# Splitting the last MLP chunk into two half-width passes across TensorE, ScalarE and VectorE, with a per-tile final scale and add

A Trainium2 kernel in raw Bass, reviewed for correctness before it was run.

## The reference

~~~python
import numpy as np
import jax
import jax.numpy as jnp
def _softmax(x, axis=-1):
    return jax.nn.softmax(x, axis=axis)
def _gelu(x):
    return jax.nn.gelu(x, approximate=True)
def _silu(x):
    return jax.nn.silu(x)
def _sigmoid(x):
    return jax.nn.sigmoid(x)
def _layernorm(x, axis=-1, eps=1e-05):
    m = jnp.mean(x, axis=axis, keepdims=True)
    v = jnp.var(x, axis=axis, keepdims=True)
    return (x - m) / jnp.sqrt(v + eps)
def _scatter_add(tgt, idx, src, axis=0):
    return tgt.at[idx].add(src)
def _segment_sum(src, seg, n):
    return jax.ops.segment_sum(src, seg, n)
kernel_name = 'mk_flamingo_gated_d1_seqx_r4_55e778'
def setup_inputs(seed: int=0):
    np.random.seed(seed)
    _w = jnp.asarray
    def _rec_inputs():
        import jax
        import jax.numpy as jnp
        _rk = jax.random.key(seed)
        x = -0.000125 + 0.9999 * jax.random.normal(jax.random.fold_in(_rk, 1), (4, 512, 512), jnp.float32)
        _lenS = 512 - jax.random.randint(jax.random.fold_in(_rk, 7), (4,), 0, max(1, 512 // 4) + 1, jnp.int32)
        _lenS2 = 512 - jax.random.randint(jax.random.fold_in(_rk, 8), (4,), 0, max(1, 512 // 4) + 1, jnp.int32)
        itok_BxS_13_99985 = jax.random.randint(jax.random.fold_in(_rk, 11), (4, 512), 13, 99986, jnp.int32)
        _ctx_2048P = jax.random.normal(jax.random.fold_in(_rk, 12), (4, 16, 512), jnp.float32)
        _ctx_2048c = jax.random.dirichlet(jax.random.fold_in(_rk, 512), 0.3 * jnp.ones((16,), jnp.float32), (4, 512))
        _ctx_2048t = jnp.einsum('bsk,bkd->bsd', _ctx_2048c, _ctx_2048P)
        _ctx_2048t = _ctx_2048t * jax.lax.rsqrt(jnp.mean(jnp.square(_ctx_2048t)) + 1e-12) * 0.953939
        ctx_2048 = 6.82029e-06 + 0.0200006 * (_ctx_2048t + 0.3 * jax.random.normal(jax.random.fold_in(_rk, 612), (4, 512, 512), jnp.float32))
        _g = jax.random.normal(jax.random.fold_in(_rk, 9001), (2, 1), jnp.float32)
        _g = jnp.sign(_g) * jnp.maximum(jnp.abs(_g), 1.0) + (_g == 0) * 1.0
        g_xattn = _g[0]
        g_ffn = _g[1]
        return (x, itok_BxS_13_99985, ctx_2048, g_xattn, g_ffn)
    x, itok_BxS_13_99985, ctx_2048, g_xattn, g_ffn = _rec_inputs()
    def _L0_xattn_setup():
        import jax, jax.numpy as jnp
        import numpy as np
        B, S, D = (4, 1024, 512)
        E = 4
        F = 2048 // E
        VOCAB = 25000
        key = jax.random.key(seed)
        k1, k2, k3, k4, k5 = jax.random.split(key, 5)
        hidden_states = jax.random.normal(k1, (B, S, D), dtype=jnp.float32)
        token_ids = jax.random.randint(k2, (B, S), 0, VOCAB, dtype=jnp.int64)
        Wg = jax.random.normal(k3, (E, F, D), dtype=jnp.float32) * 0.02
        Wu = jax.random.normal(k4, (E, F, D), dtype=jnp.float32) * 0.02
        Wd = jax.random.normal(k5, (E, D, F), dtype=jnp.float32) * 0.02
        return {'hidden_states': hidden_states, 'token_ids': token_ids, 'Wg': Wg, 'Wu': Wu, 'Wd': Wd}
    _L0_xattn_all = _L0_xattn_setup()
    _L0_xattn_in = {k: v for k, v in _L0_xattn_all.items() if k in ()}
    del _L0_xattn_all
    def _L0_ffn_setup():
        import jax, jax.numpy as jnp
        import numpy as np
        HIDDEN = 512
        INTER = 1408
        B, S = (2, 512)
        def _ternary(key, shape):
            return jax.random.randint(key, shape, -1, 2).astype(jnp.float32)
        key = jax.random.key(seed)
        ks = jax.random.split(key, 7)
        x = jax.random.normal(ks[0], (B, S, HIDDEN), dtype=jnp.float32)
        gate_w = _ternary(ks[1], (INTER, HIDDEN))
        up_w = _ternary(ks[2], (INTER, HIDDEN))
        down_w = _ternary(ks[3], (HIDDEN, INTER))
        gate_s = jax.random.uniform(ks[4], (INTER,), minval=0.01, maxval=0.1, dtype=jnp.float32)
        up_s = jax.random.uniform(ks[5], (INTER,), minval=0.01, maxval=0.1, dtype=jnp.float32)
        down_s = jax.random.uniform(ks[6], (HIDDEN,), minval=0.01, maxval=0.1, dtype=jnp.float32)
        return {'x': x, 'gate_w': gate_w, 'up_w': up_w, 'down_w': down_w, 'gate_s': gate_s, 'up_s': up_s, 'down_s': down_s}
    _L0_ffn_all = _L0_ffn_setup()
    _L0_ffn_in = {k: v for k, v in _L0_ffn_all.items() if k in ('gate_w', 'up_w', 'down_w', 'gate_s', 'up_s', 'down_s')}
    del _L0_ffn_all
    return {'x': x, 'itok_BxS_13_99985': itok_BxS_13_99985, 'ctx_2048': ctx_2048, 'g_xattn': g_xattn, 'g_ffn': g_ffn, 'L0_ffn_gate_w': _L0_ffn_in['gate_w'], 'L0_ffn_up_w': _L0_ffn_in['up_w'], 'L0_ffn_down_w': _L0_ffn_in['down_w'], 'L0_ffn_gate_s': _L0_ffn_in['gate_s'], 'L0_ffn_up_s': _L0_ffn_in['up_s'], 'L0_ffn_down_s': _L0_ffn_in['down_s']}
def reference(x, itok_BxS_13_99985, ctx_2048, g_xattn, g_ffn, L0_ffn_gate_w, L0_ffn_up_w, L0_ffn_down_w, L0_ffn_gate_s, L0_ffn_up_s, L0_ffn_down_s):
    import jax
    import jax.numpy as jnp
    def _L0_xattn_ref(hidden_states, token_ids, Wg, Wu, Wd):
        import jax, jax.numpy as jnp
        import numpy as np
        B, S, D = (4, 1024, 512)
        E = 4
        F = 2048 // E
        VOCAB = 25000
        tokens_per_expert = VOCAB // E
        tid = jnp.clip(token_ids, 0, VOCAB - 1)
        expert_ids = jnp.minimum(tid // tokens_per_expert, E - 1)
        out = jnp.zeros_like(hidden_states)
        for e in range(E):
            g = jax.nn.silu(jnp.einsum('bsd,fd->bsf', hidden_states, Wg[e]))
            u = jnp.einsum('bsd,fd->bsf', hidden_states, Wu[e])
            y = jnp.einsum('bsf,df->bsd', g * u, Wd[e])
            out = jnp.where((expert_ids == e)[..., None], y, out)
        return out
    def _L0_ffn_ref(x, gate_w, up_w, down_w, gate_s, up_s, down_s):
        import jax, jax.numpy as jnp
        import numpy as np
        HIDDEN = 512
        INTER = 1408
        B, S = (2, 512)
        def _ternary(key, shape):
            return jax.random.randint(key, shape, -1, 2).astype(jnp.float32)
        b, s, h = x.shape
        xf = x.reshape(b * s, h)
        g = jnp.einsum('th,ih->ti', xf, gate_w) * gate_s
        u = jnp.einsum('th,ih->ti', xf, up_w) * up_s
        hdn = jax.nn.silu(g) * u
        out = jnp.einsum('ti,hi->th', hdn, down_w) * down_s
        return out.reshape(b, s, -1)
    x = x + jnp.tanh(g_xattn[0]) * _L0_xattn_ref(_layernorm(x, axis=-1), itok_BxS_13_99985, ctx_2048, ctx_2048, ctx_2048)
    x = x + jnp.tanh(g_ffn[0]) * _L0_ffn_ref(_layernorm(x, axis=-1), L0_ffn_gate_w, L0_ffn_up_w, L0_ffn_down_w, L0_ffn_gate_s, L0_ffn_up_s, L0_ffn_down_s)
    return x
_drawn_inputs = setup_inputs
def setup_inputs(seed=0):
    import zlib
    import numpy as np
    out = dict(_drawn_inputs(seed))
    spreads = {}
    factors = {}
    for name, (base, spread) in spreads.items():
        noise = np.random.default_rng([zlib.crc32(name.encode()), seed]).standard_normal(out[name].shape)
        drawn = base * np.exp(spread * noise) if base else spread * noise
        out[name] = jnp.asarray(drawn.astype(out[name].dtype))
    for name, factor in factors.items():
        out[name] = (out[name] * factor).astype(out[name].dtype)
    return out
~~~

## The kernel before

This version passed the check below.

Parts that the change does not touch are left out, as marked.

~~~python
from contextlib import ExitStack
import concourse.bass as bass
from concourse import mybir
from concourse.bass import ds
F32 = mybir.dt.float32
F32R = mybir.dt.float32r
FP16 = mybir.dt.float16
I32 = mybir.dt.int32
U32 = mybir.dt.uint32
ALU = mybir.AluOpType
ACT = mybir.ActivationFunctionType
AX = mybir.AxisListType.X
P = 128
TOKENS = 2048
D = 512
KC = D // P
EXPERTS = 4
VOCAB = 25000
PER_EXPERT = VOCAB // EXPERTS
TILES = TOKENS // P
STEPS = TILES + EXPERTS - 1
CT = TOKENS // P
INTER = 1408
IC = INTER // P
BLOCK = 4
BLOCKS = TILES // BLOCK
PIECE = INTER // 2
PIECES = 2 * KC * 2
RING = 6
ROWS = 8
POOL_LO = 5
POOL_LO_NEXT = 7
POOL_LO_LATE = 14
PACKED = 15
RAWS = 4
EPS = 1e-5
LO_BITS = (1 << 12) - 1
PASSES = [(0, 0), (1, 0), (0, 1)]
CTX_WORDS = EXPERTS * KC * 2 * D
XBUF_WORDS = BLOCK * 2 * D
PREP_AT = {5: 0, 6: 1, 7: 2, 8: 3}
# ... lines 42 to 47 left out
def build(nc, x, ids, ctxT, g_x, g_f, guT, dwT, gate_s, up_s, down_s, out):
    scratch = nc.dram_tensor("x1_rows", [2 * TOKENS + STEPS * P, D], F32).ap()
# ... lines 50 to 53 left out
    with ExitStack() as ctx:
        def sb(name, shape, dt):
            return ctx.enter_context(nc.sbuf_tensor(name, shape, dt))
        def psum(name):
            return ctx.enter_context(nc.psum_tensor(name, [P, D], F32))
        def sem(name):
            return ctx.enter_context(nc.semaphore(name))
# ... lines 61 to 148 left out
        xt_ps, ht_ps = bank[6], bank[7]
        def hslot(c):
            return hp[2 if c == IC - 1 else c % 2]
        def halves(b, c):
            if isinstance(b, int) and (b, c) == (BLOCKS - 1, IC - 1):
                return slice(0, D // 2), slice(D // 2, D)
            return slice(0, D),
        def xbuf(b):
            base = CTX_WORDS - XBUF_WORDS * (b % 2)
            return work[:, ds(base, XBUF_WORDS)]
# ... lines 159 to 165 left out
        def ctx_w(e, c, s):
            return work[:, ds(e * (KC * 2 * D) + (c * 2 + s) * D, D)]
        def down_w(c, s):
            return work[:, (c * 2 + s) * D:(c * 2 + s + 1) * D]
        names = """ids_in small_in consts route_pe route_sb route_step tables_ready
# ... lines 171 to 176 left out
        S = {n: sem(n) for n in names}
# ... lines 178 to 189 left out
        def _(sp):
# ... lines 191 to 194 left out
            for s, src in enumerate((gate_s, up_s)):
                sp.dma_start(gs[:, s, :], src).then_inc(S["small_in"], 16)
            sp.wait_ge(S["table_loaded"], 1)
            for s, src in enumerate((g_x, g_f)):
                sp.dma_start(gg[:, s:s + 1], src.partition_broadcast(P)).then_inc(S["small_in"], 16)
            sp.dma_start(dsb[:, :], down_s.partition_broadcast(P)).then_inc(S["small_in"], 16)
            def piece_at(q):
                return sp.snap(q % RAWS), sp.snap(q // 2), sp.snap(q % 2), sp.snap(q - RAWS + 1), sp.snap(16 * q)
            def piece(at, row, half_):
                sp.dma_start(raw[:, ds(at, 1), :], gu_v[:, ds(row, 1), ds(half_, 1), :])\
                  .then_inc(S["piece_landed"], 16)
# ... lines 206 to 240 left out
            load_rows(0)
            for c in range(IC):
                if c < 4:
                    sp.wait_ge(S["stored"], 16 * (TILES + c))
                else:
                    sp.wait_ge(S["down_lo"], c - 3)
                sp.dma_start(rows[:, down_slot(c), :], dw_v[c]).then_inc(down_landed[c % 4], 16)
            sp.wait_ge(S["down_lo"], IC)
            load_rows(1)
            for b in range(2, BLOCKS):
                sp.wait_ge(S["out_stored"], 16 * BLOCK * (b - 1))
                load_rows(b)
            sp.wait_ge(S["out_stored"], 16 * BLOCK * (BLOCKS - 1))
            for t in range(BLOCK):
                sp.wait_ge(last_stored[t], 16)
        @block.gpsimd
        def _(pool):
# ... lines 258 to 297 left out
            for k in range(5):
# ... lines 299 to 306 left out
                if k == 2:
                    for n in range(POOL_LO_LATE, EXPERTS * KC):
                        ctx_lo(pool, n)
                    inverse_std(1)
# ... lines 311 to 314 left out
            pool.wait_ge(S["tables_ready"], 2)
            pool.wait_ge(S["rows_ready"], 1)
            store(ring_slot(0), sidx[:, 0:1])
            with pool.Fori(0, 2) as i:
                for j in range(RING):
                    k = 2 + RING * i + j
# ... lines 321 to 327 left out
                    gather(ring_slot(2 + j + 4), inow[:, 0:1])
                    pool.wait_ge(S["rows_ready"], k)
                    hold(pool)
                    store(ring_slot(2 + j - 1), inow[:, 1:2])
            for k in range(14, STEPS + 1):
# ... lines 333 to 340 left out
                pool.wait_ge(S["stored"], 16 * (k - 1))
                pool.wait_ge(S["rows_ready"], k)
                store(ring_slot(k - 1), sidx[:, k - 1:k])
            pool.wait_ge(S["oidx_ready"], 1)
            for b in range(BLOCKS):
                if b + 1 < BLOCKS:
                    for t in range(BLOCK):
                        inverse_std(STEPS + BLOCK * (b + 1) + t)
                for u in range(BLOCK):
                    n, t = BLOCK * b + u, (u + 2) % BLOCK
                    pool.wait_ge(S["rows_ready"], STEPS + n + 1)
                    if b + 1 < BLOCKS:
                        if n:
                            pool.wait_ge(S["out_stored"], 16 * n)
# ... lines 355 to 361 left out
        def _(act):
            act.wait_ge(S["consts"], 1)
            act.activation(gg[:, 0:1], half[:, :], ACT.Silu).then_inc(S["table_loaded"], 1)
            for e in range(EXPERTS):
                act.wait_ge(ctx_landed[e], 16)
                for c in range(KC):
                    act.activation(ctx_w(e, c, 0), ctx_in[:, e, c, :], ACT.Copy).then_inc(S["ctx_hi"], 1)
            act.wait_ge(S["small_in"], 16 * 5)
            act.activation(tg[:, :], gg[:, :], ACT.Tanh).then_inc(S["gates_ready"], 1)
            def x_hi(m, b, u, turned=xt_ps):
                act.wait_ge(S["xt_done"], m + 1)
                act.activation(xpart(b, u, 0), turned[:, :], ACT.Copy).then_inc(S["xhi_ready"], 1)
            def h_hi(k, last=False):
                act.wait_ge(S["ht_done"], k + 1)
                act.activation(hpart(0, last), ht_ps[:, :], ACT.Copy).then_inc(S["hhi_ready"], 1)
            def silu(k):
                act.wait_ge(S["z_done"], k + 1)
                act.activation(sh[:, :], z_ps[:, :], ACT.Silu).then_inc(S["silu_ready"], 1)
            def piece_hi(q):
                act.wait_ge(S["piece_landed"], 16 * (q + 1))
                act.activation(wgu[:, ds(q // 2, 1), 0, ds(q % 2 * PIECE, PIECE)],
                               raw[:, ds(q % RAWS, 1), :], ACT.Copy).then_inc(S["piece_hi"], 1)
            def piece_sum(q):
                act.wait_ge(S["piece_lo"], q + 1)
                act.activation(junk[:, :], wgu[:, ds(q // 2, 1), 1, ds(q % 2 * PIECE, PIECE)].bitcast(F32),
                               ACT.Abs, accum_out=lo_sums[:, ds(q, 1)]).then_inc(S["sums_done"], 1)
            x_hi(0, 0, 0)
            silu(0)
            x_hi(1, 0, 0)
            with act.Fori(1, PIECES + 1) as k:
                h_hi(k - 1)
                piece_hi(k - 1)
                silu(k)
                x_hi(k + 1, 0, 0)
                piece_sum(k - 1)
            h_hi(16)
            silu(17)
            x_hi(18, 0, 0)
            h_hi(17)
            x_hi(19, 0, 2, bank[2])
            x_hi(20, 0, 3, bank[3])
            silu(18)
            x_hi(21, 0, 0, bank[4])
            act.wait_ge(S["y_done"], STEPS - 1)
            x_hi(22, 0, 1, bank[5])
            h_hi(18, last=True)
            def down_hi(c):
                act.wait_ge(down_landed[c % 4], 16 * (c // 4 + 1))
                act.activation(down_w(c, 0), rows[:, down_slot(c), :], ACT.Copy).then_inc(S["down_hi"], 1)
            def chunk(b, c):
                n = STEPS + IC * b + c
                act.wait_ge(S["z_done"], n + 1)
                act.wait_ge(S["hlo_ready"], n)
                act.activation(sh[:, :], g_ps[:, :], ACT.Silu, scale=gs[:, 0, c:c + 1])\
                   .then_inc(S["silu_ready"], 1)
                for i, part in enumerate(halves(b, c)):
                    act.wait_ge(S["h_ready"], n + 1 + i)
                    act.activation(hslot(c)[:, 0, part], sh[:, part], ACT.Copy)\
                       .then_inc(S["hhi_ready"], 1)
            def mlp_block(b, first=False, last=False):
                for c in range(IC):
                    chunk(b, c)
                    if first:
                        for d in range(3 * c, min(3 * c + 3, IC)):
                            down_hi(d)
                    if c - 1 in PREP_AT and not last:
                        t = PREP_AT[c - 1]
                        x_hi(STEPS + BLOCK * (b + 1) + t, b + 1, (t + 2) % BLOCK)
            mlp_block(0, first=True)
            with act.Fori(1, BLOCKS - 1) as b:
                mlp_block(b)
            mlp_block(BLOCKS - 1, last=True)
        @block.vector
        def _(dve):
            steps = [0]
            def then(ins):
                steps[0] += 1
                ins.then_inc(S["route_step"], 1)
                dve.wait_ge(S["route_step"], steps[0])
            dve.memset(at_least[:, 0, :], 1.0)
            dve.memset(at_least[:, EXPERTS, :], 0.0)
            dve.memset(ones_f[:, :], 1.0)
            dve.wait_ge(S["ids_in"], 16)
            then(dve.tensor_copy(ids_f[:, :], ids_i[:, :]))
            for e in range(1, EXPERTS):
                ins = dve.tensor_scalar(at_least[:, e, :], ids_f[:, :], float(PER_EXPERT * e), None,
                                        ALU.is_ge)
            then(ins)
            then(dve.tensor_tensor(of[:, :, :], at_least[:, 0:EXPERTS, :], at_least[:, 1:EXPERTS + 1, :],
                                   ALU.subtract))
            dve.tensor_tensor_scan(seen[:, :, :].rearrange("p e c -> p (e c)"), ones_f[:, :],
                                   of[:, :, :].rearrange("p e c -> p (e c)"), 0.0, ALU.mult, ALU.add)
            then(dve.tensor_reduce(here[:, :], of[:, :, :], AX, ALU.add))
            dve.tensor_copy(here16[:, :], here[:, :]).then_inc(S["route_sb"], 1)
            dve.wait_ge(S["route_pe"], 1)
            then(dve.tensor_copy(before[:, :, :].rearrange("p a e -> p (a e)"), bank[2][:, 0:2 * EXPERTS]))
            then(dve.tensor_scalar(pad_i[:, :], before[:, 1, :], float(P - 1), None, ALU.add))
            then(dve.tensor_scalar(pad_i[:, :], pad_i[:, :], -P, None, ALU.bitwise_and))
            then(dve.tensor_copy(pad[:, :], pad_i[:, :]))
            dve.tensor_tensor_scan(pad_end[:, :], ones_f[:, 0:EXPERTS], pad[:, :], 0.0, ALU.mult, ALU.add)
            then(dve.tensor_tensor_scan(end[:, :], ones_f[:, 0:EXPERTS], before[:, 1, :], 0.0,
                                        ALU.mult, ALU.add))
            pad_start, start, offset, prior, first, gap = small
            dve.tensor_tensor(pad_start[:, :], pad_end[:, :], pad[:, :], ALU.subtract)
            dve.tensor_tensor(start[:, :], end[:, :], before[:, 1, :], ALU.subtract)
            then(dve.tensor_tensor(prior[:, :], seen[:, :, CT - 1], here[:, :], ALU.subtract))
            dve.tensor_tensor(gap[:, :], pad_start[:, :], start[:, :], ALU.subtract)
            then(dve.tensor_tensor(offset[:, :], before[:, 0, :], pad_start[:, :], ALU.add))
            then(dve.scalar_tensor_tensor(out=first[:, :], in0=offset[:, :], scalar=-1.0,
                                          in1=prior[:, :], op0=ALU.add, op1=ALU.subtract))
            def by_token(a):
                return a[:, :].unsqueeze(2).to_broadcast([P, EXPERTS, CT])
            then(dve.tensor_tensor(pos[0][:, :, :], seen[:, :, :], by_token(first), ALU.add))
            dve.tensor_tensor(pos[1][:, :, :], pos[0][:, :, :], of[:, :, :], ALU.mult)
            then(dve.tensor_tensor(pos[2][:, :, :], of[:, :, :], by_token(gap), ALU.mult))
            dve.tensor_reduce(slot[:, :], pos[1][:, :, :].rearrange("p e c -> p c e"), AX, ALU.add)
            then(dve.tensor_reduce(shift[:, :], pos[2][:, :, :].rearrange("p e c -> p c e"), AX, ALU.add))
            dve.tensor_copy(place_i[:, 0, :], slot[:, :])
            then(dve.tensor_tensor(rank[:, :], slot[:, :], shift[:, :], ALU.subtract))
# ... lines 481 to 493 left out
            dve.tensor_tensor(is_high[:, :, 2, :], is_high[:, :, 0, :], per(rank[:, :], STEPS), ALU.mult)
            for c in (slice(0, CT // 2), slice(CT // 2, CT)):
                dve.tensor_tensor(is_low[0][:, c, :], per(low[:, 0, :], P)[:, c, :], across(P)[:, c, :],
                                  ALU.is_equal).then_inc(S["route_sb"], 1)
            dve.tensor_scalar(owner[:, 0, :], tile_at[:, :], pad_end[0:1, 0:1], None, ALU.is_ge)
            then(dve.tensor_scalar(owner[:, 1, :], tile_at[:, :], pad_end[0:1, 1:2], None, ALU.is_ge))
            then(dve.tensor_tensor(owner[:, 0, :], owner[:, 0, :], owner[:, 1, :], ALU.add))
            then(dve.scalar_tensor_tensor(out=owner[:, 2, :], in0=tile_at[:, :],
                                          scalar=pad_end[0:1, 2:3], in1=owner[:, 0, :],
                                          op0=ALU.is_ge, op1=ALU.add))
            dve.wait_ge(S["route_pe"], 2)
            dve.tensor_copy(gidx[:, :], bank[3][:, STEPS:2 * STEPS]).then_inc(S["tables_ready"], 1)
            dve.tensor_scalar(owner[:, 3, :], tile_at[:, :], pad_end[0:1, 3:4], None, ALU.is_ge)
            then(dve.tensor_copy(table[:, :, :].rearrange("p a k -> p (a k)"), bank[3][:, 0:3 * STEPS]))
            dve.tensor_copy(tiles[:, :, :], owner[:, 2:4, :])
            then(dve.tensor_scalar(empty[:, 0, :], table[:, 0, :], -1.0, 1.0, ALU.mult, ALU.add))
            for i in range(2):
                dve.tensor_tensor(shifted[:, i, :], tiles[:, 0, 1 - i:1 - i + PACKED], shifts[:, :],
                                  ALU.logical_shift_left)
            then(dve.tensor_tensor(empty[:, 1, :], empty[:, 0, :], dump[:, :], ALU.mult))
            dve.tensor_tensor(sidx[:, :], empty[:, 1, :], table[:, 2, :], ALU.add)\
               .then_inc(S["tables_ready"], 1)
            dve.tensor_reduce(packed[:, :], shifted[:, :, :], AX, ALU.bitwise_xor)\
# ... lines 517 to 520 left out
            def stats(m, at):
# ... lines 522 to 525 left out
                dve.wait_ge(S["bn_mv"], m + 1)
                dve.tensor_scalar(ve[:, 0:1], mv[:, 0, 1:2], EPS, None, ALU.add)\
                   .then_inc(S["var_ready"], 1)
            def norm(m, at):
# ... lines 530 to 533 left out
            def first_stats(t):
# ... lines 535 to 540 left out
                dve.wait_ge(S["bn_mv"], m + 2)
                dve.tensor_scalar(ve[:, 1 + t:3 + t], mv[:, 1 + t:3 + t, 1], EPS, None, ALU.add)\
                   .then_inc(S["var_ready"], 2)
            def first_norm(t):
# ... lines 545 to 557 left out
            def hidden(k):
                dve.wait_ge(S["silu_ready"], k + 1)
                dve.tensor_tensor(sh[:, :], z_ps[:, :], sh[:, :], ALU.mult).then_inc(S["h_ready"], 1)
            def h_lo(k, last=False):
                dve.wait_ge(S["hhi_ready"], k + 1)
                dve.tensor_tensor(hpart(1, last), ht_ps[:, :], hpart(0, last).bitcast(F32), ALU.subtract)\
                   .then_inc(S["hlo_ready"], 1)
            def update(k):
                at = ring_slot(k)
                dve.wait_ge(S["y_done"], k + 1)
                dve.scalar_tensor_tensor(out=rows[:, ds(at, 1), :], in0=y_ps[:, :].unsqueeze(1),
                                         scalar=tg[:, 0:1], in1=rows[:, ds(at, 1), :],
                                         op0=ALU.mult, op1=ALU.add).then_inc(S["rows_ready"], 1)
            def piece_lo(q):
                dve.wait_ge(S["piece_hi"], q + 1)
                at = ds(q % 2 * PIECE, PIECE)
                dve.tensor_tensor(wgu[:, ds(q // 2, 1), 1, at], raw[:, ds(q % RAWS, 1), :],
                                  wgu[:, ds(q // 2, 1), 0, at].bitcast(F32), ALU.subtract)\
                   .then_inc(S["piece_lo"], 1)
            def check(c):
# ... lines 578 to 614 left out
            dve.wait_ge(S["gates_ready"], 1)
            with dve.Fori(1, IC + 1) as k:
                step(k)
                check(k - 1)
            dve.wait_ge(S["route_pe"], 3)
            dve.tensor_copy(oidx[:, :], bank[4][:, 0:TILES]).then_inc(S["oidx_ready"], 1)
            dve.wait_ge(S["bits_done"], IC + 1)
            dve.tensor_reduce(loose[:, 1:2], low_bits, AX, ALU.max).then_inc(S["loose_step"], 1)
            with dve.Fori(IC + 1, PIECES + 1) as k:
                step(k)
            h_lo(16)
# ... lines 626 to 631 left out
            first_norm(0)
            first_norm(1)
            dve.wait_ge(S["sums_done"], PIECES)
            dve.tensor_reduce(loose[:, 0:1], lo_sums[:, :], AX, ALU.add).then_inc(S["loose_step"], 1)
            update(16)
            dve.wait_ge(S["loose_step"], 2)
            dve.tensor_tensor(loose[:, 2:3], loose[:, 0:1], loose[:, 1:2], ALU.add)\
               .then_inc(S["loose_step"], 1)
            h_lo(17)
            dve.wait_ge(S["loose_step"], 3)
            dve.tensor_scalar(loose[:, 3:4], loose[:, 2:3], 0.0, None, ALU.not_equal)\
               .then_inc(S["loose_ready"], 1)
            x_lo(19, 0, 2, bank[2])
            dve.wait_ge(S["rows_b"], 16)
            first_stats(2)
            x_lo(20, 0, 3, bank[3])
            first_norm(2)
            first_norm(3)
            hidden(18)
            dve.wait_ge(S["loose_counted"], 1)
            dve.tensor_scalar(flag[:, :], ht_ps[0:1, 0:1], 0.0, None, ALU.is_lt)\
               .then_inc(S["flag_ready"], 1)
            x_lo(21, 0, 0, bank[4])
            x_lo(22, 0, 1, bank[5])
            update(17)
            h_lo(18, last=True)
            update(18)
            def down_lo(c):
                dve.wait_ge(S["down_hi"], c + 1)
                dve.tensor_tensor(down_w(c, 1), rows[:, down_slot(c), :], down_w(c, 0).bitcast(F32),
                                  ALU.subtract).then_inc(S["down_lo"], 1)
            def chunk(b, c):
                n = STEPS + IC * b + c
                dve.wait_ge(S["silu_ready"], n + 1)
                dve.wait_ge(S["u_done"], n - STEPS + 1)
                for part in halves(b, c):
                    dve.scalar_tensor_tensor(out=sh[:, part], in0=u_ps[:, part],
                                             scalar=gs[:, 1, c:c + 1], in1=sh[:, part],
                                             op0=ALU.mult, op1=ALU.mult).then_inc(S["h_ready"], 1)
                for i, part in enumerate(halves(b, c)):
                    dve.wait_ge(S["hhi_ready"], n + 1 + i)
                    dve.tensor_tensor(hslot(c)[:, 1, part], sh[:, part],
                                      hslot(c)[:, 0, part].bitcast(F32), ALU.subtract)\
                       .then_inc(S["hlo_ready"], 1)
            def prepare(b, t):
                m = STEPS + BLOCK * b + t
                at = row_slot(b, t)
                if t == 0:
                    dve.wait_ge(S["rows_a"], 16 * (b + 1))
                if t == 2:
                    dve.wait_ge(S["rows_b"], 16 * (b + 1))
                stats(m, at)
                norm(m, at)
            def scale(b, u):
                n = BLOCK * b + u
                buf = (tmp, xn)[u % 2]
                dve.wait_ge(S["acc_done"], n + 1)
                if u >= 2:
                    dve.wait_ge(S["rows_ready"], STEPS + n - 1)
                dve.tensor_tensor(buf[:, :].unsqueeze(1), acc_ps[u][:, :].unsqueeze(1),
                                  dsb[:, :].unsqueeze(1), ALU.mult).then_inc(S["scaled"], 1)
            def add(b, u):
                at = row_slot(b, (u + 2) % BLOCK)
                dve.wait_ge(S["scaled"], BLOCK * (b + 1) + u + 1)
                dve.tensor_tensor(rows[:, ds(at, 1), :], rows[:, ds(at, 1), :],
                                  (tmp, xn)[u % 2][:, :].unsqueeze(1), ALU.add)\
                   .then_inc(S["rows_ready"], 1)
            def finish(b):
                dve.wait_ge(S["dsb_ready"], 1)
                dve.wait_ge(S["rows_ready"], STEPS + BLOCK * b)
                for u in range(0, BLOCK, 2):
                    scale(b, u)
                    scale(b, u + 1)
                    add(b, u)
                    add(b, u + 1)
            def mlp_block(b, first=False, last=False):
                for c in range(IC):
                    chunk(b, c)
                    if first:
                        for d in range(3 * c, min(3 * c + 3, IC)):
                            down_lo(d)
                    if first and c == IC - 1:
                        dve.tensor_scalar(dsb[:, :], dsb[:, :], tg[:, 1:2], None, ALU.mult)\
                           .then_inc(S["dsb_ready"], 1)
                    if c == 0 and not first:
                        dve.wait_ge(S["xt_done"], STEPS + BLOCK * (b + 1))
                        finish(b - 1)
                    if c - 1 in PREP_AT and not last:
                        t = PREP_AT[c - 1]
                        x_lo(STEPS + BLOCK * (b + 1) + t, b + 1, (t + 2) % BLOCK)
                    if c in PREP_AT and not last:
                        if PREP_AT[c] == 0:
                            dve.wait_ge(S["rows_ready"], STEPS + BLOCK * b)
                        prepare(b + 1, PREP_AT[c])
            dve.sem_inc(S["scaled"], BLOCK)
            mlp_block(0, first=True)
            with dve.Fori(1, BLOCKS - 1) as b:
                mlp_block(b)
            mlp_block(BLOCKS - 1, last=True)
            finish(BLOCKS - 1)
        @block.tensor
        def _(pe):
            pe.wait_ge(S["consts"], 9)
            pe.wait_ge(S["route_sb"], 1)
            pe.matmul(bank[2][:, 0:EXPERTS], tri[:, :], here16[:, :], start=True, stop=True)
            pe.matmul(bank[2][:, EXPERTS:2 * EXPERTS], ones16[:, :], here16[:, :], start=True, stop=True)\
              .then_inc(S["route_pe"], 1)
            for c in range(CT):
                if c % (CT // 2) == 0:
                    pe.wait_ge(S["route_sb"], 2 + c // (CT // 2))
                mm = pe.matmul(bank[3][:, 0:3 * STEPS], is_low[0][:, c, :],
                               is_high[:, c, :, :].rearrange("p a k -> p (a k)"),
                               start=c == 0, stop=c == CT - 1)
            mm.then_inc(S["route_pe"], 1)
            def first_turn_x(t):
                pe.wait_ge(S["xn_ready"], STEPS + t + 1)
                for c in range(KC):
                    mm = pe.transpose(bank[2 + t][:, c * P:(c + 1) * P],
                                      (tmp, xn)[t % 2][:, c * P:(c + 1) * P], ident[:, :])
                mm.then_inc(S["xt_done"], 1)
            def turn_x(m):
                pe.wait_ge(S["xn_ready"], m + 1)
                if not isinstance(m, int) or m:
                    pe.wait_ge(S["xlo_ready"], m)
                for c in range(KC):
                    mm = pe.transpose(xt_ps[:, c * P:(c + 1) * P], xn[:, c * P:(c + 1) * P], ident[:, :])
                mm.then_inc(S["xt_done"], 1)
            def expert_product(out_ps, part, e):
                last = len(PASSES) * KC - 1
                for n in range(last + 1):
                    (s, w), c = PASSES[n // KC], n % KC
                    mm = pe.matmul(out_ps[:, :], part(s)[:, c * P:(c + 1) * P], ctx_w(e, c, w),
                                   start=n == 0, stop=n == last)
                return mm
            def expert(k):
                return pe.value_load(tiles[0:1, 0, ds(k, 1)], min_val=0, max_val=EXPERTS - 1)
            def first_product(k, e=None):
                e = expert(k) if e is None else e
                expert_product(z_ps, lambda s: xpart(0, 0, s), e).then_inc(S["z_done"], 1)
            def turn_h(k):
                pe.wait_ge(S["h_ready"], k + 1)
                for c in range(KC):
                    mm = pe.transpose(ht_ps[:, c * P:(c + 1) * P], sh[:, c * P:(c + 1) * P], ident[:, :])
                mm.then_inc(S["ht_done"], 1)
            def second_product(k, tiles_done=1, e=None):
                expert_product(y_ps, lambda s: hpart(s, last=isinstance(k, int) and k == STEPS - 1),
                               expert(k) if e is None else e).then_inc(S["y_done"], tiles_done)
            def before_first(k):
                pe.wait_ge(S["xlo_ready"], k + 1)
            def before_second(k):
                pe.wait_ge(S["hlo_ready"], k + 1)
                if not isinstance(k, int) or k:
                    pe.wait_ge(S["rows_ready"], k)
            pe.wait_ge(S["route_sb"], 4)
            for c in range(CT):
                mm = pe.matmul(bank[4][:, 0:TILES], is_low[1][:, c, :], is_high2[:, c, :],
                               start=c == 0, stop=c == CT - 1)
            mm.then_inc(S["route_pe"], 1)
            pe.wait_ge(S["tables_ready"], 3)
            e_0 = expert(0)
            these, ones_before = [pe.value_load(packed[0:1, i:i + 1], min_val=0, max_val=4 ** PACKED - 1)
                                  for i in range(2)]
            e_0_split = pe.snap(KC * e_0 + KC)
            turn_x(0)
            before_first(0)
# ... lines 797 to 800 left out
            turn_h(0)
            pe.wait_ge(S["ctx_lo"], EXPERTS * KC)
            def expert_step(k, e=None, e_before=None):
                before_first(k)
# ... lines 805 to 808 left out
                turn_h(k)
            with pe.Fori(1, PACKED + 1) as k:
                by = pe.snap(2 * (k - 1))
                expert_step(k, *(pe.snap((word >> by) & (EXPERTS - 1), min_val=0, max_val=EXPERTS - 1)
                                 for word in (these, ones_before)))
            expert_step(PACKED + 1)
            before_first(17)
            first_product(17)
            turn_x(18)
            before_second(16)
            second_product(16)
            turn_h(17)
            first_turn_x(0)
            first_turn_x(1)
            before_first(18)
            def last_tiles(empty):
                if empty:
                    pe.sem_inc(S["z_done"], 1)
                else:
                    first_product(18)
                before_second(17)
                pe.wait_ge(S["loose_ready"], 1)
                pe.matmul(ht_ps[0:1, 0:1], loose[:, 3:4], half[:, :], start=True, stop=True)\
                  .then_inc(S["loose_counted"], 1)
                second_product(17, 2 if empty else 1, e=e_17)
                first_turn_x(2)
                first_turn_x(3)
                pe.wait_ge(S["flag_ready"], 1)
                turn_h(18)
                if not empty:
                    before_second(18)
                    second_product(18)
            e_17 = expert(17)
            no_18 = pe.value_load(tiles[0:1, 1, STEPS - 1:STEPS], min_val=0, max_val=1)
            with pe.If(no_18 > 0):
                last_tiles(empty=True)
            with pe.Else():
                last_tiles(empty=False)
            def inner_product(out_ps, b, row, c, passes):
                last = len(passes) * KC - 1
                for n in range(last + 1):
                    (w, s), h = passes[n // KC], n % KC
                    moving = xbuf(b).rearrange("p (u s h j) -> p s h u j", u=BLOCK, s=2, h=KC)[:, s, h]
                    mm = pe.matmul(out_ps[:, :], wgu[:, row + h, w, c * P:(c + 1) * P], moving,
                                   start=n == 0, stop=n == last)
                return mm
            def down_product(b, c, passes):
                pe.wait_ge(S["hlo_ready"], STEPS + IC * b + c + 1)
                pe.wait_ge(S["down_lo"], c + 1)
                for u in range(BLOCK):
                    if len(halves(b, c)) == 2 and u == BLOCK // 2:
                        pe.wait_ge(S["hlo_ready"], STEPS + IC * b + c + 2)
                    if c == 0:
                        pe.wait_ge(S["scaled"], BLOCK * b + u + 1)
                    for n, (w, s) in enumerate(passes):
                        mm = pe.matmul(acc_ps[u][:, :], hslot(c)[:, s, u * P:(u + 1) * P],
                                       down_w(c, w), start=c == 0 and n == 0,
                                       stop=c == IC - 1 and n == len(passes) - 1)
                    if c == IC - 1:
                        mm.then_inc(S["acc_done"], 1)
            def second_mlp(passes):
                with pe.Fori(0, BLOCKS) as b:
                    pe.wait_ge(S["xlo_ready"], STEPS + BLOCK * (b + 1))
                    for c in range(IC):
                        n = STEPS + IC * b + c
                        pe.wait_ge(S["silu_ready"], n)
                        inner_product(g_ps, b, 0, c, passes).then_inc(S["z_done"], 1)
                        if c == 0:
                            pe.wait_ge(S["rows_ready"], STEPS)
                        pe.wait_ge(S["h_ready"], n)
                        inner_product(u_ps, b, KC, c, passes).then_inc(S["u_done"], 1)
                        if c - 1 in PREP_AT:
                            with pe.If(b < BLOCKS - 1):
                                turn_x(STEPS + BLOCK * (b + 1) + PREP_AT[c - 1])
                        if c:
                            down_product(b, c - 1, passes)
                        else:
                            with pe.If(b > 0):
                                down_product(b - 1, IC - 1, passes)
                down_product(BLOCKS - 1, IC - 1, passes)
            pe.wait_ge(S["flag_ready"], 1)
            has_lo = pe.value_load(flag[0:1, 0:1], min_val=0, max_val=1)
            with pe.If(has_lo < 1):
                second_mlp([(0, 0), (0, 1)])
            with pe.Else():
                second_mlp([(0, 0), (1, 0), (0, 1)])
def kernel(x, itok_BxS_13_99985, ctx_2048, g_xattn, g_ffn, L0_ffn_gate_w, L0_ffn_up_w,
           L0_ffn_down_w, L0_ffn_gate_s, L0_ffn_up_s, L0_ffn_down_s):
    import numpy as np
    import concourse.bacc as bacc
    from concourse.bass_utils import run_bass_kernel_spmd
    x, ids, ctx, gate, up, down = (np.asarray(a) for a in (
        x, itok_BxS_13_99985, ctx_2048, L0_ffn_gate_w, L0_ffn_up_w, L0_ffn_down_w))
    arrays = {
        "x": np.ascontiguousarray(x.reshape(TOKENS, D)),
        "ids": np.ascontiguousarray(ids.reshape(P, CT)),
        "ctxT": np.ascontiguousarray(ctx.transpose(0, 2, 1)),
        "g_x": np.asarray(g_xattn),
        "g_f": np.asarray(g_ffn),
        "guT": np.ascontiguousarray(np.concatenate([gate.T, up.T])),
        "dwT": np.ascontiguousarray(down.T),
        "gate_s": np.ascontiguousarray(np.asarray(L0_ffn_gate_s).reshape(IC, P).T),
        "up_s": np.ascontiguousarray(np.asarray(L0_ffn_up_s).reshape(IC, P).T),
        "down_s": np.asarray(L0_ffn_down_s),
    }
    nc = bacc.Bacc("TRN2", target_bir_lowering=False, num_devices=1)
    args = [nc.dram_tensor(n, a.shape, mybir.dt.from_np(a.dtype), kind="ExternalInput").ap()
            for n, a in arrays.items()]
    out = nc.dram_tensor("out", (TOKENS, D), F32, kind="ExternalOutput").ap()
    build(nc, *args, out)
    r = run_bass_kernel_spmd(nc, [arrays], core_ids=[0])
    return r.results[0]["out"].reshape(4, TOKENS // 4, D)
~~~

## The change

The change shortens the tail of the second MLP. The last chunk of the last block computes its gate and up products two token tiles at a time, so SiLU and the multiply of the first half can run while TensorE computes the second half. The down products of the last two chunks are then issued tile by tile. Each accumulator therefore finishes early, and its scale, add and store can start at once.

~~~diff
--- before.py
+++ after.py
@@ -409,12 +409,13 @@
                 act.wait_ge(down_landed[c % 4], 16 * (c // 4 + 1))
                 act.activation(down_w(c, 0), rows[:, down_slot(c), :], ACT.Copy).then_inc(S["down_hi"], 1)
             def chunk(b, c):
                 n = STEPS + IC * b + c
-                act.wait_ge(S["z_done"], n + 1)
                 act.wait_ge(S["hlo_ready"], n)
-                act.activation(sh[:, :], g_ps[:, :], ACT.Silu, scale=gs[:, 0, c:c + 1])\
-                   .then_inc(S["silu_ready"], 1)
+                for i, part in enumerate(halves(b, c)):
+                    act.wait_ge(S["z_done"], n + 1 + i)
+                    act.activation(sh[:, part], g_ps[:, part], ACT.Silu, scale=gs[:, 0, c:c + 1])\
+                       .then_inc(S["silu_ready"], 1)
                 for i, part in enumerate(halves(b, c)):
                     act.wait_ge(S["h_ready"], n + 1 + i)
                     act.activation(hslot(c)[:, 0, part], sh[:, part], ACT.Copy)\
                        .then_inc(S["hhi_ready"], 1)
@@ -661,11 +662,11 @@
                 dve.tensor_tensor(down_w(c, 1), rows[:, down_slot(c), :], down_w(c, 0).bitcast(F32),
                                   ALU.subtract).then_inc(S["down_lo"], 1)
             def chunk(b, c):
                 n = STEPS + IC * b + c
-                dve.wait_ge(S["silu_ready"], n + 1)
-                dve.wait_ge(S["u_done"], n - STEPS + 1)
-                for part in halves(b, c):
+                for i, part in enumerate(halves(b, c)):
+                    dve.wait_ge(S["silu_ready"], n + 1 + i)
+                    dve.wait_ge(S["u_done"], n - STEPS + 1 + i)
                     dve.scalar_tensor_tensor(out=sh[:, part], in0=u_ps[:, part],
                                              scalar=gs[:, 1, c:c + 1], in1=sh[:, part],
                                              op0=ALU.mult, op1=ALU.mult).then_inc(S["h_ready"], 1)
                 for i, part in enumerate(halves(b, c)):
@@ -727,9 +728,11 @@
             mlp_block(0, first=True)
             with dve.Fori(1, BLOCKS - 1) as b:
                 mlp_block(b)
             mlp_block(BLOCKS - 1, last=True)
-            finish(BLOCKS - 1)
+            for u in range(BLOCK):
+                scale(BLOCKS - 1, u)
+                add(BLOCKS - 1, u)
         @block.tensor
         def _(pe):
             pe.wait_ge(S["consts"], 9)
             pe.wait_ge(S["route_sb"], 1)
@@ -843,50 +846,71 @@
             with pe.If(no_18 > 0):
                 last_tiles(empty=True)
             with pe.Else():
                 last_tiles(empty=False)
-            def inner_product(out_ps, b, row, c, passes):
+            def inner_product(out_ps, b, row, c, passes, tiles=slice(0, BLOCK)):
                 last = len(passes) * KC - 1
                 for n in range(last + 1):
                     (w, s), h = passes[n // KC], n % KC
-                    moving = xbuf(b).rearrange("p (u s h j) -> p s h u j", u=BLOCK, s=2, h=KC)[:, s, h]
-                    mm = pe.matmul(out_ps[:, :], wgu[:, row + h, w, c * P:(c + 1) * P], moving,
+                    moving = xbuf(b).rearrange("p (u s h j) -> p s h u j", u=BLOCK, s=2, h=KC)[:, s, h, tiles]
+                    mm = pe.matmul(out_ps[:, tiles.start * P:tiles.stop * P],
+                                   wgu[:, row + h, w, c * P:(c + 1) * P], moving,
                                    start=n == 0, stop=n == last)
                 return mm
+            def down_tile(c, u, passes):
+                for n, (w, s) in enumerate(passes):
+                    mm = pe.matmul(acc_ps[u][:, :], hslot(c)[:, s, u * P:(u + 1) * P],
+                                   down_w(c, w), start=c == 0 and n == 0,
+                                   stop=c == IC - 1 and n == len(passes) - 1)
+                if c == IC - 1:
+                    mm.then_inc(S["acc_done"], 1)
             def down_product(b, c, passes):
                 pe.wait_ge(S["hlo_ready"], STEPS + IC * b + c + 1)
                 pe.wait_ge(S["down_lo"], c + 1)
                 for u in range(BLOCK):
-                    if len(halves(b, c)) == 2 and u == BLOCK // 2:
-                        pe.wait_ge(S["hlo_ready"], STEPS + IC * b + c + 2)
                     if c == 0:
                         pe.wait_ge(S["scaled"], BLOCK * b + u + 1)
-                    for n, (w, s) in enumerate(passes):
-                        mm = pe.matmul(acc_ps[u][:, :], hslot(c)[:, s, u * P:(u + 1) * P],
-                                       down_w(c, w), start=c == 0 and n == 0,
-                                       stop=c == IC - 1 and n == len(passes) - 1)
-                    if c == IC - 1:
-                        mm.then_inc(S["acc_done"], 1)
+                    down_tile(c, u, passes)
+            def inner_chunk(b, c, passes):
+                n = STEPS + IC * b + c
+                pe.wait_ge(S["silu_ready"], n)
+                inner_product(g_ps, b, 0, c, passes).then_inc(S["z_done"], 1)
+                if c == 0:
+                    pe.wait_ge(S["rows_ready"], STEPS)
+                pe.wait_ge(S["h_ready"], n)
+                inner_product(u_ps, b, KC, c, passes).then_inc(S["u_done"], 1)
+            def last_chunk(passes):
+                b, c = BLOCKS - 1, IC - 1
+                n = STEPS + IC * b + c
+                for i in range(2):
+                    pair = slice(2 * i, 2 * i + 2)
+                    pe.wait_ge(S["silu_ready"], n)
+                    inner_product(g_ps, b, 0, c, passes, pair).then_inc(S["z_done"], 1)
+                    pe.wait_ge(S["h_ready"], n)
+                    inner_product(u_ps, b, KC, c, passes, pair).then_inc(S["u_done"], 1)
+                pe.wait_ge(S["hlo_ready"], n)
+                pe.wait_ge(S["down_lo"], IC)
+                for u in range(BLOCK):
+                    down_tile(c - 1, u, passes)
+                    pe.wait_ge(S["hlo_ready"], n + 1 + u // 2)
+                    down_tile(c, u, passes)
             def second_mlp(passes):
                 with pe.Fori(0, BLOCKS) as b:
                     pe.wait_ge(S["xlo_ready"], STEPS + BLOCK * (b + 1))
-                    for c in range(IC):
-                        n = STEPS + IC * b + c
-                        pe.wait_ge(S["silu_ready"], n)
-                        inner_product(g_ps, b, 0, c, passes).then_inc(S["z_done"], 1)
-                        if c == 0:
-                            pe.wait_ge(S["rows_ready"], STEPS)
-                        pe.wait_ge(S["h_ready"], n)
-                        inner_product(u_ps, b, KC, c, passes).then_inc(S["u_done"], 1)
+                    for c in range(IC - 1):
+                        inner_chunk(b, c, passes)
                         if c - 1 in PREP_AT:
                             with pe.If(b < BLOCKS - 1):
                                 turn_x(STEPS + BLOCK * (b + 1) + PREP_AT[c - 1])
                         if c:
                             down_product(b, c - 1, passes)
                         else:
                             with pe.If(b > 0):
                                 down_product(b - 1, IC - 1, passes)
-                down_product(BLOCKS - 1, IC - 1, passes)
+                    with pe.If(b < BLOCKS - 1):
+                        inner_chunk(b, IC - 1, passes)
+                        down_product(b, IC - 2, passes)
+                last_chunk(passes)
             pe.wait_ge(S["flag_ready"], 1)
             has_lo = pe.value_load(flag[0:1, 0:1], min_val=0, max_val=1)
             with pe.If(has_lo < 1):
                 second_mlp([(0, 0), (0, 1)])
~~~

## The check

The check is the build for the chip, then a run in the instruction-level simulator with its race detector on. The run must end, and the outputs must be finite and agree with the reference within bounds. The ways it can end:

A. it passes
B. a data race: two accesses to the same memory (SBUF, PSUM or DRAM) that nothing orders, a PSUM bank conflict among them
C. a semaphore race: a wait that different increments can meet, or an increment or clear that is not ordered with a wait and can change what the wait sees
D. deadlock or hang: instructions wait on each other for ever, whether the build finds the cycle, the simulator stops, or the run times out
E. NaN or inf turns up in an output or on the way
F. wrong values: finite, but they differ from the reference by more than the check allows
G. a read of memory that was never written or still holds another tile's data, or an access out of bounds
H. the build refuses the kernel: no space, an operand or instruction that the hardware rules do not allow, or a check of the builder such as low-precision accumulation
I. the chip stops the program with an error

## The review, before the run

**Counts for the last chunk.** Here `n = 19 + 33 + 10 = 62`.
- TensorE raises `z_done` to 63 and 64, and `u_done` to 44 and 45.
- ScalarE waits `n + 1 + i` = 63, 64 and raises `silu_ready` to the same values.
- VectorE waits `silu_ready` 63, 64 and `u_done` `n - STEPS + 1 + i` = 44, 45.
- `h_ready`, `hhi_ready` and `hlo_ready` all reach 64.
- The down tiles wait `n + 1 + u // 2` = 63, 63, 64, 64.

In the last chunk each of these semaphores is raised by compute instructions of one engine, so no wait is ambiguous. For a loop register `b`, `halves` gives one slice and the old counts remain.

**Deadlock.** ScalarE now waits `hlo_ready` before `z_done`. It already needed both, and neither depends on its own next step. TensorE waits only on chunk 61 before both halves. No cycle found.

**Loop restructuring.** Blocks 0–2 still run chunk 10 and then down product 9 under `pe.If(b < BLOCKS - 1)`. Block 3 leaves both to `last_chunk`. Chunk 10 of block `b - 1` is still consumed at `c == 0`. `PREP_AT` needs `c` up to 9, which `range(IC - 1)` covers. `acc_done` still ends at 16.

**SBUF.** `hslot(9)` is `hp[1]` and `hslot(10)` is `hp[2]`, and nothing overwrites them before the tail reads them. The halves of `sh` are disjoint. ScalarE's `hlo_ready >= 62` covers the previous readers of `sh`.

**Final scale/add.** The new loop drops `finish`'s waits.
- `dsb_ready` was already awaited in `finish(0)`.
- The dropped `rows_ready >= 31` protected `tmp` and `xn` from `add(2, 2)` and `add(2, 3)`. Later VectorE multiplies raise `h_ready`, ScalarE answers with `hhi_ready`, and VectorE waits on that. Those adds are therefore complete by in-order completion.
- `scaled` is 4 + 12 + u + 1, matching `add`. For `u >= 2`, `scale` still waits for the add that used its buffer.

**Shapes and numerics.** `[:, s, h, tiles]` gives [128, 2, 128] against a 256-column output, the same form as before at half width. `start` on the second half clears written-bits for the whole bank, but the first half's group is closed and its data stays. Values should be right.

**PSUM banks: the place that deserves least trust.** `g_ps` and `u_ps` are [128, 512] fp32, one bank each. Both halves of a product therefore share a bank and all quadrants. After the first gate half, ScalarE reads `g_ps[:, 0:256]`. For `i = 1` TensorE executes `pe.wait_ge(S["silu_ready"], n)` with the same `n = 62`, which was already met before the first half. Nothing makes the write of `g_ps[:, 256:512]` wait for that read, which finishes at `silu_ready` 63.

The up product has the same gap. `pe.wait_ge(S["h_ready"], n)` is again 62, while VectorE's read of `u_ps[:, 0:256]` finishes at 63.

The bytes are disjoint, but the Trainium skill's PSUM page says TensorE writing and another engine reading one bank and quadrant collide even at disjoint columns. It asks for semaphore guards by bank.

Timing hides it. About eight 256-column matmuls of the other product lie between the read's start and the conflicting write, so the two probably do not overlap. No semaphore guarantees this. In the code shown, the old version never let TensorE write a bank with an outstanding reader. Waits for `n + i` would order these pairs.

A detector that checks ordering per bank reports this. One that compares only bytes, or only actual overlap in time, would let it through.

Chances: A 0.32, B 0.60, C 0.02, D 0.02, E 0.005, F 0.01, G 0.01, H 0.01, I 0.005.

Forecast: B

## The result

The version failed with a data race.

~~~text
PsumBankConflict: PSUM bank conflict (core 0): Activation READ(bank0) and the earlier PE WRITE(bank0) both use PSUM bank 0, partitions 0-31, and nothing orders them: the earlier instruction is PE instruction #1731 and engine Activation is only synchronized with PE instructions through #1715. Two engines may not access one 2048-byte PSUM bank within the same 32-partition quadrant at the same time, reads included and whether or not their bytes overlap (here partitions 0-127 on PE and 0-127 on Activation): the bank is one single-ported RAM per partition and the hardware does not arbitrate. On trn2 the NEFF runs to completion and NRT reports TRAINIUM_NC_ERROR_TYPE_PSUM_COLLISION (NRT_EXEC_COMPLETED_WITH_ERR, code 1004), a colliding read can return corrupted data and a colliding Activation or DVE write is mostly dropped; measured for every pairing of a PE write, an Activation read or write and a DVE read or write in one block, clean across quadrants and across banks. Order the two with a semaphore wait, or put them on different banks. (neuron-cc's scheduler fences such pairs, in a pass concourse does not run; Tile serializes the accesses to each PSUM bank.)
Prior Instruction I-3533 :  PE Matmult out=[dt.float32@bank0_set+256:[[512, 128], [1, 256]]] in=[dt.float32r@work_set+15232:[[20480, 128], [1024, 2], [1, 128]], dt.float32r@wgu_set+9728:[[22528, 128], [1, 128]]] start_tensor_calc=False stop_tensor_calc=True tile_size=(128, 128) tile_position=(0, 0)  update:S[z_done]++1
Current Instruction I-1068 : ACT Activation wait:S[z_done]>=63 out=[dt.float32@sh_set:[[512, 128], [1, 256]]] in=[dt.float32@bank0_set:[[512, 128], [1, 256]], 0, dt.float32@gs_set+10:[[22, 128], [1, 1]], 0] func=ActivationFunctionType.Silu  update:S[silu_ready]++1
~~~

## The repair

A later version passed the same check. Against the failing version:

~~~diff
--- before.py
+++ after.py
@@ -147,18 +147,22 @@
         z_ps, y_ps, g_ps, u_ps = bank[0], bank[1], bank[0], bank[1]
         acc_ps = bank[2:6]
         xt_ps, ht_ps = bank[6], bank[7]
         def hslot(c):
             return hp[2 if c == IC - 1 else c % 2]
         def halves(b, c):
             if isinstance(b, int) and (b, c) == (BLOCKS - 1, IC - 1):
                 return slice(0, D // 2), slice(D // 2, D)
             return slice(0, D),
+        def gate_ps(i):
+            return (bank[0], bank[6])[i]
+        def up_ps(i):
+            return (bank[1], bank[7])[i]
         def xbuf(b):
             base = CTX_WORDS - XBUF_WORDS * (b % 2)
             return work[:, ds(base, XBUF_WORDS)]
         def xpart(b, u, s):
             base = CTX_WORDS - XBUF_WORDS * (b % 2)
             return work[:, ds(base + (2 * u + s) * D, D)]
         def hpart(s, last=False):
             if last:
                 return hp[0][:, s, :]
@@ -407,19 +411,19 @@
             h_hi(18, last=True)
             def down_hi(c):
                 act.wait_ge(down_landed[c % 4], 16 * (c // 4 + 1))
                 act.activation(down_w(c, 0), rows[:, down_slot(c), :], ACT.Copy).then_inc(S["down_hi"], 1)
             def chunk(b, c):
                 n = STEPS + IC * b + c
                 act.wait_ge(S["hlo_ready"], n)
                 for i, part in enumerate(halves(b, c)):
                     act.wait_ge(S["z_done"], n + 1 + i)
-                    act.activation(sh[:, part], g_ps[:, part], ACT.Silu, scale=gs[:, 0, c:c + 1])\
+                    act.activation(sh[:, part], gate_ps(i)[:, part], ACT.Silu, scale=gs[:, 0, c:c + 1])\
                        .then_inc(S["silu_ready"], 1)
                 for i, part in enumerate(halves(b, c)):
                     act.wait_ge(S["h_ready"], n + 1 + i)
                     act.activation(hslot(c)[:, 0, part], sh[:, part], ACT.Copy)\
                        .then_inc(S["hhi_ready"], 1)
             def mlp_block(b, first=False, last=False):
                 for c in range(IC):
                     chunk(b, c)
                     if first:
@@ -660,19 +664,19 @@
             def down_lo(c):
                 dve.wait_ge(S["down_hi"], c + 1)
                 dve.tensor_tensor(down_w(c, 1), rows[:, down_slot(c), :], down_w(c, 0).bitcast(F32),
                                   ALU.subtract).then_inc(S["down_lo"], 1)
             def chunk(b, c):
                 n = STEPS + IC * b + c
                 for i, part in enumerate(halves(b, c)):
                     dve.wait_ge(S["silu_ready"], n + 1 + i)
                     dve.wait_ge(S["u_done"], n - STEPS + 1 + i)
-                    dve.scalar_tensor_tensor(out=sh[:, part], in0=u_ps[:, part],
+                    dve.scalar_tensor_tensor(out=sh[:, part], in0=up_ps(i)[:, part],
                                              scalar=gs[:, 1, c:c + 1], in1=sh[:, part],
                                              op0=ALU.mult, op1=ALU.mult).then_inc(S["h_ready"], 1)
                 for i, part in enumerate(halves(b, c)):
                     dve.wait_ge(S["hhi_ready"], n + 1 + i)
                     dve.tensor_tensor(hslot(c)[:, 1, part], sh[:, part],
                                       hslot(c)[:, 0, part].bitcast(F32), ALU.subtract)\
                        .then_inc(S["hlo_ready"], 1)
             def prepare(b, t):
                 m = STEPS + BLOCK * b + t
@@ -875,24 +879,24 @@
                 pe.wait_ge(S["silu_ready"], n)
                 inner_product(g_ps, b, 0, c, passes).then_inc(S["z_done"], 1)
                 if c == 0:
                     pe.wait_ge(S["rows_ready"], STEPS)
                 pe.wait_ge(S["h_ready"], n)
                 inner_product(u_ps, b, KC, c, passes).then_inc(S["u_done"], 1)
             def last_chunk(passes):
                 b, c = BLOCKS - 1, IC - 1
                 n = STEPS + IC * b + c
+                pe.wait_ge(S["silu_ready"], n)
+                pe.wait_ge(S["h_ready"], n)
                 for i in range(2):
                     pair = slice(2 * i, 2 * i + 2)
-                    pe.wait_ge(S["silu_ready"], n)
-                    inner_product(g_ps, b, 0, c, passes, pair).then_inc(S["z_done"], 1)
-                    pe.wait_ge(S["h_ready"], n)
-                    inner_product(u_ps, b, KC, c, passes, pair).then_inc(S["u_done"], 1)
+                    inner_product(gate_ps(i), b, 0, c, passes, pair).then_inc(S["z_done"], 1)
+                    inner_product(up_ps(i), b, KC, c, passes, pair).then_inc(S["u_done"], 1)
                 pe.wait_ge(S["hlo_ready"], n)
                 pe.wait_ge(S["down_lo"], IC)
                 for u in range(BLOCK):
                     down_tile(c - 1, u, passes)
                     pe.wait_ge(S["hlo_ready"], n + 1 + u // 2)
                     down_tile(c, u, passes)
             def second_mlp(passes):
                 with pe.Fori(0, BLOCKS) as b:
                     pe.wait_ge(S["xlo_ready"], STEPS + BLOCK * (b + 1))
~~~

## Which parts matter

Each of these was run through the same check:

- only the part of the repair at lines 156 to 156 (from `def xbuf(b):`) of the failing version: failed with a data race, as before
- the repair without its part at lines 416 to 416 (from `act.activation(sh[:, part], g_ps[:, part], ACT.Silu, scale=gs[:, 0, c:`) of the failing version: gave wrong values ("output 0 (4, 512, 512): relative error 1.073e-01 (under 2e-2 is asked for); farthest at (3, 14, 466): 3.123330593109131 for -1.0239157676696777")
- the repair without its part at lines 669 to 669 (from `dve.scalar_tensor_tensor(out=sh[:, part], in0=u_ps[:, part],`) of the failing version: gave wrong values ("output 0 (4, 512, 512): relative error 1.177e-01 (under 2e-2 is asked for); farthest at (3, 14, 226): -3.426288604736328 for 1.2622239589691162")
- the repair without its part at lines 884 to 889 (from `for i in range(2):`) of the failing version: failed with a data race, as before

## Why

**The fault.** In `last_chunk` the gate product is written as two halves of one bank. Both trips of `for i in range(2):` call `inner_product(g_ps, b, 0, c, passes, pair)`, and `g_ps` is `bank[0]`. ScalarE reads the first half as soon as its own waits are met, and nothing makes TensorE hold back the second half until that read is over.

The wait before each gate half is `pe.wait_ge(S["silu_ready"], n)`. With `n = 19 + 11 * 3 + 10 = 62`, the value is the same in both trips. It is met once ScalarE has read chunk 9's gate bank. The read of the first half raises `silu_ready` to 63, and no TensorE instruction waits for 63 before writing columns 256 to 511.

**The message.** The PE instruction writes `bank0_set+256` for 256 columns and updates `z_done`, so it ends the second gate half.
- Its moving operand starts at 15232. `xbuf(3)` starts at 16384 - 4096 = 12288. The difference is 2944 = 2 * 1024 + 512 + 3 * 128, which is tile 2, low part, `h = 3`.
- The weight offset 9728 = 3 * 2816 + 10 * 128 is row 3, chunk 10.

The Activation waits `z_done>=63`, reads `bank0_set` columns 0 to 255 and scales by `gs_set+10`. It is the first half's SiLU. `z_done` 63 covers TensorE only up to the end of the first gate half, which is #1715. The gap of 16 to #1731 fits eight up matmuls and eight gate matmuls, that is, the two-pass branch. The bytes are disjoint, but the check orders accesses by bank and quadrant.

The up product has the same shape. `pe.wait_ge(S["h_ready"], n)` is 62 in both trips, while VectorE's read of `u_ps[:, 0:256]` ends at `h_ready` 63. The run stopped at bank 0, so no separate report for bank 1 is shown.

**The repair.** It gives the second half its own banks: `gate_ps(1)` is `bank[6]` and `up_ps(1)` is `bank[7]`. Bank 0 and bank 1 are then not written again after their first half, so the reader and the next write no longer share a bank. This cures the hazard rather than hiding it.

The new banks are free by then. TensorE's wait on `xlo_ready` at the top of the block 3 trip covers the last turned x in bank 6. Bank 7 was last used in the expert phase.

The runs of parts separate the pieces:
- The helper definitions alone still race.
- Without the `last_chunk` part, TensorE still writes both halves to banks 0 and 1, and the race stays.
- Without the ScalarE or the VectorE part the check finds wrong values instead. That engine reads columns 256 to 511 of the old bank, which still hold chunk 9's product. These two parts keep the readers in step with the writer; the bank change in `last_chunk` removes the race.

The repair also moves both waits ahead of the loop. They still protect banks 0 and 1 from being overwritten before chunk 9 is read. No run tells whether the move itself matters; by the code, the old positions would do (not run).

The tile-by-tile down products, the `inner_chunk` split and the final `scale`/`add` loop are unchanged in the version that passes, so they are not part of the fault. Waiting for `n + i` in place of `n` would also order the pairs, at the cost of holding TensorE until each read ends (not run).

## On a chip

It could do harm on a chip. The Trainium skill's PSUM page records that a TensorE write and a ScalarE read of one bank and quadrant at the same time raise `PSUM_COLLISION` even at disjoint columns, and the reader mostly gets wrong data. Whether the two would overlap in time on a chip was not run; nothing in the code prevents it.

## The review in hindsight

The forecast was right. The deciding step was to put the same `n = 62` into both trips of `pe.wait_ge(S["silu_ready"], n)` and see that the read ending at 63 had no waiter, then to apply the bank rule despite disjoint columns.

One step was weak: "Timing hides it." It counted eight matmuls from the start of ScalarE's read and took that start to follow the first gate half. ScalarE first executes `act.wait_ge(S["hlo_ready"], n)`, so its read cannot start until VectorE has finished chunk 9's low part. That comes after `h_ready` 62, ScalarE's copy and VectorE's subtract. TensorE needs only `h_ready` 62 to run the first up half and go on to the second gate half. The read can therefore slip onto, or behind, the second gate half. The report lists the PE write as the earlier of the two.

The 0.32 left on A rested partly on that margin and on doubt whether the detector orders by bank. The review's own summary of the bank rule gave no ground to expect a check by bytes alone.

## What to carry to other kernels

When one PSUM product is split into column halves so that a reader can start early, the second half's write may share a bank with the first half's read. Check that some wait orders that write after that read; if the second half goes to another bank instead, check that every earlier use of that bank is ordered before the write. On a semaphore that only counts up, a wait whose value does not change with the trip adds no ordering after the first trip. When the output moves to another bank, move every reader with it: leaving one behind turned the race into wrong values here.
